# A change to a kernel

A Trainium2 kernel in raw Bass. Each change is traced through the code before it is run; then its result is given, and at the end why.

## The inputs

From the reference program:

~~~python
kernel_name = 'mk_vit_tower_d1_tok_img1024_r4_126472'
~~~

The reference program's inputs, by name, type and shape:

~~~text
x: float32 [16, 4, 128, 256]
L0_tok_w1: float32 [32, 128]
L0_tok_b1: float32 [32]
L0_tok_w2: float32 [512, 32]
L0_tok_b2: float32 [512]
L0_attn_Wq: float32 [256, 256]
L0_attn_Wk: float32 [256, 256]
L0_attn_Wv: float32 [256, 256]
L0_attn_Wo: float32 [256, 256]
L0_attn_rel_emb: float32 [32, 16]
L0_ffn_Wg: float32 [256, 8]
L0_ffn_bg: float32 [8]
L0_ffn_W1: float32 [8, 256, 1024]
L0_ffn_b1: float32 [8, 1024]
L0_ffn_W2: float32 [8, 1024, 256]
L0_ffn_b2: float32 [8, 256]
~~~

## The kernel

This version passes the check below. Parts that the changes do not touch are left out, as marked.

~~~python
from contextlib import ExitStack
import numpy as np
import concourse.bass as bass
from concourse import mybir
F32 = mybir.dt.float32
I32 = mybir.dt.int32
U32 = mybir.dt.uint32
ALU = mybir.AluOpType
ACT = mybir.ActivationFunctionType
AX = mybir.AxisListType
P = 128
B, G, S, D = 16, 4, 128, 256
DC = D // P
# ... lines 14 to 18 left out
E, H, TOPK = 8, 1024, 2
HC = H // P
BUCKETS, MAX_DIST = 32, 128
LN_EPS = 1e-5
GATE_EPS = 1e-12
NG = 4
N_TOK = B * S
# ... lines 26 to 32 stand in the diff
LROWS = (E * REGION + P) // P
FOLD = 16
META = 4
HIGHEST = 3.0e38
def relative_buckets():
    r = np.arange(-(S - 1), S)
    half, exact = BUCKETS // 2, BUCKETS // 4
    far = np.maximum(np.abs(r), 1).astype(np.float32) / np.float32(exact)
    far = np.log(far) / np.float32(np.log(MAX_DIST / exact)) * np.float32(half - exact)
    far = np.minimum(exact + far.astype(np.int32), half - 1)
    bucket = np.where(r > 0, half, 0) + np.where(np.abs(r) < exact, np.abs(r), far)
    return (np.arange(BUCKETS)[:, None] == bucket[None, :]).astype(np.float32)
def vit_layer_kernel(nc, x, tok_w1, tok_b1, tok_w2, tok_b2, Wq, Wk, Wv, Wo, rel_emb,
# ... lines 46 to 50 left out
    meta_dram = nc.dram_tensor("meta_dram", [E * REGION + P, META], F32)
    sum_dram = nc.dram_tensor("sum_dram", [N_TOK + P, D], F32)
    with ExitStack() as ctx:
        def sb(name, shape, dt=F32):
            return ctx.enter_context(nc.sbuf_tensor(name, shape, dt))
# ... lines 56 to 61 left out
        fold = sb("fold", [P, DC * H])
# ... lines 63 to 79 left out
        before = sb("before", [P, P])
        ones = sb("ones", [P, P])
# ... lines 82 to 90 left out
        mv = [sb(f"mv{i}", [P, 2]) for i in range(2)]
        ve = [sb(f"ve{i}", [P, 1]) for i in range(2)]
        rstd = [sb(f"rstd{i}", [P, 1]) for i in range(2)]
# ... lines 94 to 109 stand in the diff
        e_tiles = sb("e_tiles", [1, E])
        b1T = sb("b1T", [P, E * HC])
        c_i = sb("c_i", [1, E], I32)
# ... lines 113 to 130 left out
        padrecs = sel[:, 800:800 + LROWS * META]
# ... lines 132 to 134 left out
        xs = [fold[:, i * D:(i + 1) * D] for i in range(2)]
        ysum = fold[:, 2 * D:3 * D]
        yout = fold[:, 3 * D:4 * D]
        xsT = fold[:, 4 * D:5 * D]
        metas = sel[:, 1800:1800 + TILES * META]
        row_no = metas.bitcast(I32)
        c_ge, c_gt = (fold[0:1, 1280 + i * LATE * E:1280 + (i + 1) * LATE * E] for i in range(2))
        c_w, incl = (fold[0:1, 1648 + i * E * E:1648 + (i + 1) * E * E] for i in range(2))
        c_e, c_off, c_in, tile_no = (fold[0:1, 1776 + i * LATE:1776 + (i + 1) * LATE] for i in range(4))
        c_step, c_room = (fold[0:1, 1870 + i * E:1870 + (i + 1) * E] for i in range(2))
        taken, taken_step = fold[0:1, 1890:1890 + E + 1], fold[0:1, 1900:1900 + E]
        psS = [ps("psS0"), ps("psS1")]
        psP = [ps("psP0"), ps("psP1")]
        psQK = ps("psQK")
        psVO = ps("psVO")
        psCX = ps("psCX")
        psG = ps("psG")
        LGC, RKC = DC * S, DC * S + E
# ... lines 153 to 181 left out
        ln2, ln2_pow, xn2_out, h_out = sem("ln2"), sem("ln2_pow"), sem("xn2_out"), sem("h_out")
        x2T_ps, x2T_sb, lg_ps, lg_sb = sem("x2T_ps"), sem("x2T_sb"), sem("lg_ps"), sem("lg_sb")
        top_step = sem("top_step")
        gate_step, gate_exp, gate_exp_in = sem("gate_step"), sem("gate_exp"), sem("gate_exp_in")
        rank_ps, pos_ok, scat = sem("rank_ps"), sem("pos_ok"), sem("scat")
        cnt_step, tables_ok = sem("cnt_step"), sem("tables_ok")
# ... lines 188 to 194 left out
        LN2_N = 4
        GATE_N = 9
        MASKS_AT, COUNTED_AT = 3, 8
        def hcol(b, n=1):
            return h_all[:, bass.ds(b * D, n * D)]
        def chunks(t, n, w):
            return t.rearrange("p (n w) -> p n w", n=n, w=w)
        def over(t, n):
            return t.unsqueeze(2).to_broadcast([t.shape[0], t.shape[1], n])
        def under(t, n):
            return t.unsqueeze(1).to_broadcast([t.shape[0], n, t.shape[1]])
        def later(b, n=0):
            return not isinstance(b, int) or b > n
# ... lines 208 to 221 left out
        def _(sp):
# ... lines 223 to 230 left out
            def store_xn2(b):
                sp.wait_ge(ln2, LN2_N * (b + 1))
                sp.dma_start(xn_dram.ap()[bass.ds(b * S, S), :], xn2[:, :]).then_inc(xn2_out, 16)
                sp.dma_start(sum_dram.ap()[bass.ds(b * S, S), :], hcol(b)).then_inc(h_out, 16)
# ... lines 235 to 247 left out
            sp.wait_ge(tables_ok, 1)
            sp.wait_ge(scat, 16 * TOPK * EARLY_B)
            def load_records(j):
                row = sp.value_load(tile_row[0:1, bass.ds(j, 1)], min_val=0, max_val=E * REGION)
                sp.dma_start(metas[:, bass.ds(j * META, META)],
                             meta_dram.ap()[bass.ds(row, P), :]).then_inc(metas_in, 16)
            def load_w1(j, u):
# ... lines 255 to 257 left out
                sp.dma_start(w1c[u][:, :].rearrange("p (e c h) -> p e c h", e=1, c=DC),
                             W1[bass.ds(e, 1)].rearrange("e (c p) h -> p e c h", p=P)).then_inc(w1c_in[u], 16)
            def next_records(j):
                row = sp.value_load(tile_row[0:1, bass.ds(j, 1)], min_val=0, max_val=E * REGION)
                sp.wait_ge(metas_in, 16 * j)
                sp.dma_start(metas[:, bass.ds(j * META, META)],
                             meta_dram.ap()[bass.ds(row, P), :]).then_inc(metas_in, 16)
# ... lines 265 to 279 left out
            next_records(EARLY - 1)
            load_w1(EARLY - 2, 0)
            sp.wait_ge(tables_ok, 2)
            sp.wait_ge(scat, 16 * TOPK * B)
            next_records(EARLY)
            load_w1(EARLY - 1, 1)
            with sp.Fori(EARLY // 2, TILES // 2) as t:
# ... lines 287 to 298 left out
        def _(pool):
            pool.memset(ident[:, :], 0.0).then_inc(gp_const, 1)
            pool.memset(mirror, 0.0).then_inc(gp_const, 1)
            pool.memset(before[:, :], 1.0).then_inc(gp_const, 1)
            pool.memset(hmask[:, :], -float(HD) ** -0.5).then_inc(gp_const, 1)
            pool.memset(padrecs[:, :], 0.0).then_inc(gp_const, 1)
            pool.memset(counts[:, :], 0.0).then_inc(gp_const, 1)
# ... lines 306 to 310 left out
            pool.affine_select(out=before[:, :], in_=before[:, :], compare_op=ALU.is_gt, fill=0.0,
# ... lines 312 to 316 left out
            pool.iota(e_no[:, :], pattern=[[1, E]], base=0, channel_multiplier=0,
                      allow_small_or_imprecise_dtypes=True).then_inc(gp_const, 1)
            pool.iota(counts[0:1, 0:E], pattern=[[REGION, E]], base=0, channel_multiplier=0,
# ... lines 320 to 322 left out
            pool.iota(meta[:, :].bitcast(I32), pattern=[[S, B], [0, TOPK * META]], base=0, channel_multiplier=1) \
# ... lines 324 to 331 left out
            def rstd_of(i, ln, n, done):
                pool.wait_ge(ln, n)
                pool.wait_ge(dv_const, 1)
                pool.tensor_tensor(rstd[i][:, :], ve[i][:, :], minus_half[:, :], ALU.pow) \
                    .then_inc(done, 1)
            def scatter_records(g, a, b):
# ... lines 338 to 362 stand in the diff
                if n > 1:
                    pool.wait_ge(xpart_ok, n - 1)
                src, w = chunks(xw2[:, n * NG * G * D:(n + 1) * NG * G * D], NG, G * D), G * D // 2
                part_sums = chunks(fold, NG, w)
                while w >= FOLD:
                    dst = part_sums[:, :, 0:w] if w > FOLD else chunks(folded, B, FOLD)[:, n * NG:(n + 1) * NG]
                    i = pool.tensor_tensor(dst, src[:, :, 0:w], src[:, :, w:2 * w], ALU.add)
# ... lines 370 to 377 left out
            rstd_of(0, ln1, 3, ln1_pow)
            fold_images(2)
            step(0, late=False)
            fold_images(3)
            pool.wait_ge(xpart_ok, 3)
            pool.iota(tile_no, pattern=[[1, LATE]], base=0, channel_multiplier=0,
                      allow_small_or_imprecise_dtypes=True).then_inc(gp_late, 1)
            pool.memset(incl, 1.0).then_inc(gp_late, 1)
            pool.memset(taken, 0.0).then_inc(gp_late, 1)
# ... lines 387 to 400 stand in the diff
                    pool.wait_ge(xsT_ps, j - 1)
                own_wait(pool)
                pool.indirect_dma_start(
                    out=xs[j % 2], out_offset=None, in_=xn_dram.ap()[0:EARLY_B * S if j < EARLY else N_TOK, :],
                    in_offset=bass.IndirectOffsetOnAxis(ap=row_no[:, j * META:j * META + 1], axis=0)) \
                    .then_inc(x_gath[j % 2], 16)
            def scatter(j):
                pool.wait_ge(y_sb, j + 2)
                own_wait(pool)
                pool.indirect_dma_start(
                    out=sum_dram.ap()[0:EARLY_B * S if j < EARLY else N_TOK + P, :],
                    out_offset=bass.IndirectOffsetOnAxis(ap=row_no[:, j * META + 2:j * META + 3], axis=0),
                    in_=yout, in_offset=None, compute_op=ALU.add).then_inc(y_scat, 16)
# ... lines 414 to 421 stand in the diff
                    pool.wait_ge(xn2_out, 16 * B)
# ... lines 423 to 430 stand in the diff
        def _(act):
            act.dma_start(rel_hot_s, rel_hot).then_inc(relemb_in, 16)
            act.dma_start(rel_emb_s, rel_emb).then_inc(relemb_in, 16)
            act.dma_start(tok_w1_raw, tok_w1).then_inc(small_in, 16)
            act.dma_start(chunks(tok_w2_raw, G, TOKH), tok_w2.rearrange("(c g) h -> c g h", g=G)) \
                .then_inc(small_in, 16)
            act.dma_start(tb1[:, :], tok_b1.unsqueeze(1)).then_inc(small_in, 16)
            act.dma_start(tb2[:, :], tok_b2.rearrange("(c g) -> c g", g=G)).then_inc(small_in, 16)
            act.dma_start(b1_raw, b1.rearrange("e (c p) -> (e c) p", p=P)).then_inc(small_in, 16)
            act.dma_start(chunks(wg_s[:, :], DC, E), Wg.rearrange("(c p) e -> p c e", p=P)) \
# ... lines 441 to 443 left out
            act.copy(rel_rows, psG[0:HEADS, 0:NREL]).then_inc(rel_sb, 1)
# ... lines 445 to 447 left out
            act.dma_start(chunks(rel_mirror[:, :], HEADS, S),
                          bass.AP(rel_dram, 0, [(1, P), (NREL + 1, HEADS), (1, S)])) \
                .then_inc(rel_in, 16)
            def select_hidden(n, a, b):
                act.wait_ge(tokh_ps, n + 1)
                act.activation(tokh[:, a:b], psG[0:TOKH, 256 + a:256 + b], ACT.Gelu_apprx_tanh,
                               bias=tb1[:, 0:1], scale=1.0 / D).then_inc(tokh_sb, 1)
            def select_exps(n, a, b):
                act.wait_ge(tl_step, 6 * n + 3)
                act.activation(part(te, a, b), part(tl, a, b), ACT.Exp).then_inc(te_sb, 1)
            def first_group(b):
                act.wait_ge(tl_step, 6 if isinstance(b, int) and b < NG else 12)
                act.activation(hcol(b), xw2[:, bass.ds(b * (G * D), D)], ACT.Copy,
                               scale=tsel[:, bass.ds(b, 1)]).then_inc(tok_first, 1)
            def cxT_evac(b):
                act.wait_ge(cxT_ps, b + 1)
                if later(b):
# ... lines 465 to 467 left out
                lo = 0 if later(b, 1) else DC * S
                hi = DC * S if isinstance(b, int) and b >= B else 2 * DC * S
                act.copy(cxT[:, lo:hi], psCX[:, lo:hi]).then_inc(cxT_sb, 1)
            def qk_evac(b):
                act.wait_ge(qk_ps, b + 1)
                if later(b):
# ... lines 474 to 482 left out
            def exp(b, u, c):
                act.wait_ge(s_min, NCH * b + c + 1)
                if c == 0 and later(b, 1):
                    act.wait_ge(s_rcp, b - 1)
                own_wait(act)
                for n in range(CH):
# ... lines 489 to 491 left out
                    i = act.activation(blk, blk, ACT.Exp, bias=smin[:, k:k + 1], scale=-1.0,
                                       accum_out=ssum[:, k:k + 1])
                i.then_inc(s_exp, 1)
            def v_evac(b):
                act.wait_ge(v_ps, b + 1)
                if later(b):
                    act.wait_ge(pv_ps, NCH * b)
                if later(b, 1):
                    act.wait_ge(h2_sb, b - 1)
                act.copy(v_s[:, :], psVO[:, 0:D]).then_inc(v_sb, 1)
            def x2T_evac(b):
# ... lines 503 to 505 left out
                act.copy(x2T[:, :], psG[:, 0:DC * S]).then_inc(x2T_sb, 1)
            def step(i, u, front=True, back=True, late=True, nxt=True, batch=None):
                if nxt:
                    first_group(i + 1)
                if back:
                    exp(i - 1, 1 - u, 2)
                if front:
                    qk_evac(i)
                if back:
                    pT_evac(i - 1, 0)
                    pT_evac(i - 1, 1)
                    exp(i - 1, 1 - u, 3)
                if batch is not None:
                    gate_exps(batch)
                if back:
                    pT_evac(i - 1, 2)
                    pT_evac(i - 1, 3)
                if front:
                    exp(i, u, 0)
                if late:
                    x2T_evac(i - 2)
                if front:
                    exp(i, u, 1)
                if back or nxt:
                    cxT_evac(i + 1)
                if front:
# ... lines 532 to 538 stand in the diff
            cxT_evac(0)
            step(0, 0, back=False, late=False)
            step(1, 1, late=False)
# ... lines 542 to 558 stand in the diff
            hidden_ps = (psS, psP)
            def hidden_activation(j, u):
                e = act.value_load(tile_e[0:1, bass.ds(j, 1)], min_val=0, max_val=E - 1)
                if later(j, 1):
                    act.wait_ge(y_ps, j)
                for c in range(HC):
                    if c % 4 == 0:
                        act.wait_ge(hid_ps, 2 * j + c // 4 + 1)
                    i = act.activation(hT[u][:, c * P:(c + 1) * P],
                                       hidden_ps[u][c // 4][:, c % 4 * P:(c % 4 + 1) * P],
                                       ACT.Gelu, bias=b1T[:, bass.ds(e * HC + c, 1)])
                    if c % 4 == 3:
                        i.then_inc(hT_sb, 1)
            hidden_activation(0, 0)
            hidden_activation(1, 1)
# ... lines 574 to 581 stand in the diff
                    hidden_activation(2 * t + u, u)
            act.wait_ge(tables_ok, 2)
            with act.Fori(EARLY // 2, TILES // 2) as t:
# ... lines 585 to 588 left out
        def _(pe):
            pe.sem_inc(y_ps, 1)
            pe.wait_ge(relemb_in, 16 * 2)
            pe.matmul(psG[0:HEADS, 0:NREL], rel_emb_s, rel_hot_s, start=True, stop=True).then_inc(rel_ps, 1)
# ... lines 593 to 613 left out
            def select_hiddens(n, a, b):
                pe.wait_ge(xsum_ok, n + 1)
                pe.wait_ge(rel_sb, 1)
                pe.matmul(psG[0:TOKH, 256 + a:256 + b], w1T_tok[:, :], xsum[:, a:b], start=True, stop=True) \
                    .then_inc(tokh_ps, 1)
            def select_logits(n, a, b):
                pe.wait_ge(tokh_sb, n + 1)
                for g in range(G):
                    i = pe.matmul(psG[:, 288 + g * B + a:288 + g * B + b], w2T_tok[:, g * P:(g + 1) * P],
                                  tokh[:, a:b], start=True, stop=True)
                i.then_inc(tl_ps, 1)
            def turn_both(b):
                if later(b, 1):
# ... lines 627 to 629 left out
                if not (isinstance(b, int) and b >= B):
                    pe.wait_ge(ln1, LN1_N * (b + 1))
                    if later(b):
# ... lines 633 to 637 left out
            def project_qk(b):
                pe.wait_ge(cxT_sb, b + 1)
                if later(b):
# ... lines 641 to 667 left out
            def context(b, u, c):
                pe.wait_ge(s_exp, NCH * b + c + 1)
                if c >= 2 or later(b):
# ... lines 671 to 686 left out
            def out_project(b):
                pe.wait_ge(cxT_sb, b + 3)
                pe.wait_ge(v_sb, min(b + 2, B) if isinstance(b, int) else b + 2)
                if later(b):
# ... lines 691 to 695 left out
            def turn_xn2(b, batch):
                pe.wait_ge(ln2, LN2_N * (b + 1))
                if isinstance(b, int) and b == 0:
                    pe.wait_ge(tl_step, 1)
                else:
                    pe.wait_ge(lg_sb, b)
                if isinstance(b, int) and b == 1:
                    pe.wait_ge(tl_step, 7)
                if batch is not None:
                    pe.wait_ge(gate_step, GATE_N * batch + COUNTED_AT)
                for c in range(DC):
                    i = pe.transpose(psG[:, c * S:(c + 1) * S], xn2[:, c * P:(c + 1) * P], ident[:, :])
                i.then_inc(x2T_ps, 1)
            def gate_logits(b):
                pe.wait_ge(x2T_sb, b + 1)
                for c in range(DC):
                    i = pe.matmul(psG[:, LGC:LGC + E], x2T[:, c * S:(c + 1) * S], wg_s[:, c * E:(c + 1) * E],
                                  start=(c == 0), stop=(c == DC - 1))
                i.then_inc(lg_ps, 1)
# ... lines 715 to 725 stand in the diff
                    project_qk(i)
                if back:
                    context(i - 1, 1 - u, 0)
                    context(i - 1, 1 - u, 1)
                if late:
                    out_project(i - 2)
# ... lines 732 to 738 stand in the diff
                    values(i - 1, 1)
                if front:
                    scores(i, 0)
                if back:
                    context(i - 1, 1 - u, 3)
                    values(i - 1, 2)
                if front:
                    scores(i, 1)
                if back:
                    values(i - 1, 3)
                if late:
                    turn_xn2(i - 2, batch)
                if front:
                    scores(i, 2)
                if back or nxt:
                    turn_both(i + 1)
                if front:
                    scores(i, 3)
                if late:
                    gate_logits(i - 2)
# ... lines 759 to 761 left out
            step(0, 0, back=False, late=False)
            step(1, 1, late=False)
            select_hiddens(1, NG, B)
            pe.wait_ge(tokh_sb, 2)
# ... lines 766 to 782 stand in the diff
                for c in range(DC):
                    i = pe.transpose(psQK[:, c * P:(c + 1) * P], xs[u][:, c * P:(c + 1) * P], ident[:, :])
                i.then_inc(xsT_ps, 1)
            hidden_ps = (psS, psP)
            def hidden(j, u, k):
                pe.wait_ge(xsT_sb, j + 1)
                pe.wait_ge(w1c_in[u], 16 * (k + 1))
                if later(j, 1):
# ... lines 791 to 798 left out
            def second(j, u, e):
                pe.wait_ge(hT_sb, 2 * j + 2)
                pe.wait_ge(y_step, j + 1)
                if not later(j):
                    pe.wait_ge(h2_sb, B)
                for c in range(HC):
                    i = pe.matmul(psVO[:, 0:D], hT[u][:, c * P:(c + 1) * P],
                                  xw2[:, bass.ds(e * (HC * D) + c * D, D)],
                                  start=(c == 0), stop=(c == HC - 1))
                i.then_inc(y_ps, 1)
            def expert(j):
                return pe.value_load(tile_e[0:1, bass.ds(j, 1)], min_val=0, max_val=E - 1)
            pe.wait_ge(w2_in, 16 * E)
            pe.wait_ge(tables_ok, 1)
            def tile(j, u, k, nxt=True):
                e = expert(j - 1)
                hidden(j, u, k)
                if nxt:
                    turn_xs(j + 1, 1 - u, k + u)
                second(j - 1, 1 - u, e)
            turn_xs(0, 0, 0)
            hidden(0, 0, 0)
# ... lines 821 to 833 stand in the diff
                tile(2 * t + 2, 0, t + 1)
            pe.wait_ge(tables_ok, 2)
            with pe.Fori(EARLY // 2, TILES // 2 - 1) as t:
# ... lines 837 to 839 left out
            tile(TILES - 1, 0, TILES // 2, nxt=False)
            second(TILES - 1, 0, expert(TILES - 1))
        @block.vector
        def _(dve):
# ... lines 844 to 846 left out
            dve.memset(ones[:, :], 1.0).then_inc(dv_const, 1)
# ... lines 848 to 850 left out
            dve.tensor_scalar(chunks(padrecs.bitcast(I32), LROWS, META)[:, :, 2:3], pad_slot.unsqueeze(2),
                              float(N_TOK), None, ALU.add).then_inc(pad_ok, 1)
# ... lines 853 to 861 left out
            dve.tensor_reduce(xsum[:, 0:NG], chunks(xw2[:, 0:NG * G * D], NG, G * D), AX.X, ALU.add) \
                .then_inc(xsum_ok, 1)
            for c in range(NCH):
                dve.wait_ge(rel_ps, c + 2)
                dve.tensor_scalar(relb[:, c * 512:(c + 1) * 512], (psS + psP)[c][:, :], -1.0, None,
                                  ALU.mult).then_inc(rel_sb, 1)
            def select_weights(n, a, b):
# ... lines 869 to 872 left out
                dve.tensor_tensor(tl_v, part(psG[:, 288:288 + G * B], a, b), over(tb2[:, :], b - a), ALU.add) \
                    .then_inc(tl_step, 1)
                dve.wait_ge(tl_step, k + 1)
                dve.tensor_reduce(tmx[:, a:b], by_image(tl_v), AX.X, ALU.max).then_inc(tl_step, 1)
                dve.wait_ge(tl_step, k + 2)
                dve.tensor_tensor(tl_v, tl_v, under(tmx[:, a:b], G), ALU.subtract).then_inc(tl_step, 1)
                dve.wait_ge(te_sb, n + 1)
                dve.tensor_reduce(tsm[:, a:b], by_image(te_v), AX.X, ALU.add).then_inc(tl_step, 1)
                dve.wait_ge(tl_step, k + 4)
                dve.reciprocal(trc[:, a:b], tsm[:, a:b]).then_inc(tl_step, 1)
                dve.wait_ge(tl_step, k + 5)
                dve.tensor_tensor(ts_v, te_v, under(trc[:, a:b], G), ALU.mult).then_inc(tl_step, 1)
                dve.wait_ge(tl_step, k + 6)
            def norm_stats(i, src, sm, n):
# ... lines 887 to 892 left out
                dve.tensor_scalar(ve[i][:, :], mv[i][:, 1:2], LN_EPS, None, ALU.add).then_inc(sm, 1)
# ... lines 894 to 897 left out
            def select_groups(b, done=None):
                dve.wait_ge(tok_first, b + 1)
                for g in range(1, G):
# ... lines 901 to 906 left out
                    dve.scalar_tensor_tensor(out=hcol(b), in0=xw2[:, bass.ds(b * (G * D) + g * D, D)],
                                             scalar=tsel[:, bass.ds(b + g * B, 1)], in1=hcol(b),
                                             op0=ALU.mult, op1=ALU.add).then_inc(tok_acc, 1)
# ... lines 910 to 917 left out
            def biased(b, u, c):
# ... lines 919 to 924 left out
                for n in range(CH):
                    h = c * CH + n
                    i = dve.tensor_tensor_reduce(
                        prob[u % 2][:, h * S:(h + 1) * S], psS[c % 2][:, n * S:(n + 1) * S],
                        relb[:, h * S:(h + 1) * S], 1.0, HIGHEST, ALU.add, ALU.min,
                        smin[:, HEADS * (u % 2) + h:HEADS * (u % 2) + h + 1])
                i.then_inc(s_min, 1)
            def reciprocals(b, u):
                dve.wait_ge(s_exp, NCH * (b + 1))
                if later(b):
                    dve.wait_ge(ctx_ok, b)
                dve.reciprocal(srcp[:, :], ssum[:, HEADS * u:HEADS * (u + 1)]).then_inc(s_rcp, 1)
            def normalise(b):
                dve.wait_ge(s_rcp, b + 1)
                dve.wait_ge(pv_ps, NCH * (b + 1))
                if later(b):
                    dve.wait_ge(cxT_ps, b + 2)
                dve.tensor_tensor(chunks(ctx_n[:, :], HEADS, HD), chunks(psCX[:, 0:D], HEADS, HD),
                                  over(srcp[:, :], HD), ALU.mult).then_inc(ctx_ok, 1)
            def residual(b):
                dve.wait_ge(o_ps, b + 1)
                dve.wait_ge(v_ps, min(b + 3, B) if isinstance(b, int) else b + 3)
                dve.tensor_tensor(hcol(b), hcol(b), psVO[:, D:2 * D], ALU.add).then_inc(h2_sb, 1)
                dve.wait_ge(h2_sb, b + 1)
                norm_stats(1, hcol(b), ln2, LN2_N * b)
            def second_norm(b):
# ... lines 951 to 953 left out
                norm_out(1, hcol(b), ln2, ln2_pow, b, xn2[:, :])
            def keep_logits(b):
                dve.wait_ge(lg_ps, b + 1)
                dve.tensor_tensor(lg_all[:, bass.ds(b * E, E)], psG[:, LGC:LGC + E], bg_s[:, :], ALU.add) \
                    .then_inc(lg_sb, 1)
            def top_two(b, s):
                dve.wait_ge(lg_sb, b + 1)
                dve.max(out=top8[:, s * E:(s + 1) * E], in_=lg_all[:, bass.ds(b * E, E)]).then_inc(top_step, 1)
            def top_index(b, s):
# ... lines 963 to 1005 stand in the diff
                elif done is not None:
                    top_two(*done)
                    top_index(*done)
                if gate is not None:
                    gate_inputs(gate)
                if front:
                    mask_keys(dve, i, 0)
                    if not later(i, 2):
                        mask_keys(dve, i, 1)
                if late:
                    residual(i - 2)
                if nxt:
                    first_norm(i + 1)
                if place is not None:
                    rows(place)
                if back:
                    reciprocals(i - 1, 1 - u)
                if late:
                    second_norm(i - 2)
                if gate is not None:
                    masks(gate)
                if front:
                    biased(i, u, 0)
                    biased(i, u, 1)
                if gate is not None:
                    gates(gate)
                if back:
                    normalise(i - 1)
                if front:
                    biased(i, u, 2)
                    biased(i, u, 3)
                if late:
                    keep_logits(i - 2)
# ... lines 1039 to 1041 left out
            step(0, 0, back=False, late=False)
            step(1, 1, late=False)
            dve.wait_ge(xpart_ok, B // NG - 1)
            dve.tensor_reduce(xsum[:, NG:B], chunks(folded, B, FOLD)[:, NG:B], AX.X, ALU.add) \
# ... lines 1046 to 1058 stand in the diff
                n[0] += 1
                dve.wait_ge(cnt_step, n[0])
            te_ = lambda t, a, b: t[:, 0:a * b].rearrange("p (a b) -> p a b", a=a, b=b)
            def tile_table(at, tiles, rounding, late):
                then(dve.tensor_scalar(c_i[:, :], counts[0:1, 0:E], float(rounding), None, ALU.add))
                then(dve.tensor_scalar(c_i[:, :], c_i[:, :], 7, None, ALU.arith_shift_right))
                then(dve.tensor_tensor(c_t[:, :], c_i[:, :], e_tiles[:, :], ALU.subtract))
                if late:
                    then(dve.tensor_tensor(c_t[:, :], c_t[:, :], taken[:, 0:E], ALU.subtract))
                then(dve.tensor_tensor(te_(c_w, E, E), te_(incl, E, E), under(c_t[:, :], E), ALU.mult))
                dve.tensor_scalar(c_step[:, :], c_t[:, :], -1.0, float(ROW_TILES), ALU.mult, ALU.add)
                then(dve.tensor_reduce(c_end[:, :], te_(c_w, E, E), AX.X, ALU.add))
                if late:
                    then(dve.tensor_tensor(c_step[:, :], c_step[:, :], taken_step[:, :], ALU.add))
                then(dve.tensor_tensor(te_(c_ge, tiles, E), over(tile_no[:, 0:tiles], E), under(c_end[:, :], tiles),
                                       ALU.is_ge))
                then(dve.tensor_tensor(te_(c_gt, tiles, E), te_(c_ge, tiles, E), under(c_step[:, :], tiles),
                                       ALU.mult))
                dve.tensor_reduce(c_e[:, 0:tiles], te_(c_ge, tiles, E), AX.X, ALU.add)
                then(dve.tensor_reduce(c_off[:, 0:tiles], te_(c_gt, tiles, E), AX.X, ALU.add))
                dve.tensor_scalar(tile_e[:, at:at + tiles], c_e[:, 0:tiles], float(E - 1), None, ALU.min)
                then(dve.tensor_tensor(c_in[:, 0:tiles], tile_no[:, 0:tiles], c_off[:, 0:tiles], ALU.add))
                if late:
                    then(dve.tensor_scalar(c_in[:, 0:tiles], c_in[:, 0:tiles], taken[:, 0:1], float(E * ROW_TILES),
                                           ALU.add, ALU.min))
                dve.tensor_scalar(tile_row[:, at:at + tiles], c_in[:, 0:tiles], float(P), None, ALU.mult) \
                    .then_inc(tables_ok, 1)
            def tiles_taken():
                then(dve.tensor_tensor(c_room[:, :], c_t[:, :], c_end[:, :], ALU.subtract))
# ... lines 1088 to 1101 stand in the diff
                if later(j):
                    dve.wait_ge(hid_ps, 2 * j)
                dve.tensor_copy(xsT, psQK[:, 0:D]).then_inc(xsT_sb, 1)
            def result(j, e):
                dve.wait_ge(y_ps, j + 2)
                dve.wait_ge(y_sb, j + 1)
                dve.tensor_tensor(ysum, psVO[:, 0:D], relb[:, bass.ds(e * D, D)], ALU.add).then_inc(y_step, 1)
# ... lines 1109 to 1111 left out
                dve.tensor_scalar(yout, ysum, metas[:, bass.ds(j * META + 1, 1)], None, ALU.mult) \
                    .then_inc(y_sb, 1)
            def expert(j):
# ... lines 1115 to 1147 stand in the diff
                xs_evac(j + 1)
                result(j - 1, expert(j - 1))
            for j in range(TILES - 2, TILES):
# ... lines 1151 to 1167 left out
~~~

## The check

Each version is built for the chip and then run in the instruction-level simulator with its race detector on. The run must end, and the outputs must be finite and agree with the reference within bounds. A version can fail by a data race, a semaphore race, a deadlock, NaN or inf, wrong values, a read of memory that it has not written, or a refusal by the build. The simulator fills memory that was never written with NaN and refuses most reads of bytes that still belong to an earlier tile.

## Change 1, to the kernel above

~~~diff
--- before.py
+++ after.py
@@ -26,7 +26,9 @@
 SLOTS = N_TOK * TOPK
 TILES = SLOTS // P + E - 1
 REGION = N_TOK + P
-EARLY_B = 3 * (B // 4)
+BATCHES = ((0, 4), (4, 4), (8, 2), (10, 6))
+NB = max(n for _, n in BATCHES)
+EARLY_B = BATCHES[-1][0]
 EARLY = (EARLY_B * S * TOPK - E * (P - 1)) // P
 LATE = TILES - EARLY
 ROW_TILES = REGION // P
@@ -94,16 +96,16 @@
         wg_s = sb("wg_s", [P, DC * E])
         bg_s = sb("bg_s", [P, E])
         lg_all = sb("lg_all", [P, B * E])
-        top8 = sb("top8", [P, NG * E])
-        index8 = sb("index8", [P, NG * E], U32)
-        picked = sb("picked", [P, NG * TOPK])
-        hot = sb("hot", [P, NG * TOPK * E])
-        at_row = sb("at_row", [P, NG * TOPK * E])
-        below = sb("below", [P, NG])
-        second_e = sb("second_e", [P, NG])
-        gate_sum = sb("gate_sum", [P, NG])
-        counts = sb("counts", [P, (NG + 1) * E])
-        pos_f = sb("pos_f", [P, NG * TOPK])
+        top8 = sb("top8", [P, NB * E])
+        index8 = sb("index8", [P, NB * E], U32)
+        picked = sb("picked", [P, NB * TOPK])
+        hot = sb("hot", [P, NB * TOPK * E])
+        at_row = sb("at_row", [P, NB * TOPK * E])
+        below = sb("below", [P, NB])
+        second_e = sb("second_e", [P, NB])
+        gate_sum = sb("gate_sum", [P, NB])
+        counts = sb("counts", [P, (NB + 1) * E])
+        pos_f = sb("pos_f", [P, NB * TOPK])
         pos = sb("pos", [P, B * TOPK], I32)
         meta = sb("meta", [P, B * TOPK * META])
         e_no = sb("e_no", [P, E])
@@ -338,25 +340,24 @@
                 pool.wait_ge(pos_ok, g + 1)
                 pool.wait_ge(pad_out, 16)
                 own_wait(pool)
-                for i in range(g * NG * TOPK + a, g * NG * TOPK + b):
+                for i in range(BATCHES[g][0] * TOPK + a, BATCHES[g][0] * TOPK + b):
                     pool.indirect_dma_start(
                         out=meta_dram.ap()[:, :],
                         out_offset=bass.IndirectOffsetOnAxis(ap=pos[:, i:i + 1], axis=0),
                         in_=meta[:, i * META:(i + 1) * META], in_offset=None).then_inc(scat, 16)
-            def step(i, front=True, late=True, nxt=True, batch=None, half=0):
+            def step(i, nxt=True, late=True):
                 if nxt:
                     rstd_of(0, ln1, LN1_N * (i + 1) + 3, ln1_pow)
-                if front and later(i, 2):
+                if later(i, 2):
                     mask_keys(pool, i, 1)
                 if late:
                     rstd_of(1, ln2, LN2_N * (i - 2) + 3, ln2_pow)
-                if batch is not None:
-                    scatter_records(batch, half * NG, (half + 1) * NG)
-            def group(g):
-                step(g * NG + 6)
-                step(g * NG + 7)
-                step(g * NG + 8, batch=g, half=0)
-                step(g * NG + 9, batch=g, half=1)
+                for g, (first, n) in enumerate(BATCHES[:-1]):
+                    half = i - (first + n + 4)
+                    if n * TOPK > 4 and 0 <= half < 2:
+                        scatter_records(g, half * n, (half + 1) * n)
+                    elif n * TOPK == 4 and half == 0:
+                        scatter_records(g, 0, n * TOPK)
             fold_steps = [0]
             def fold_images(n):
                 pool.wait_ge(x_in[n], 16 * NG)
@@ -387,14 +388,9 @@
             pool.wait_ge(gp_late, 3)
             pool.affine_select(out=incl, in_=incl, compare_op=ALU.is_ge, fill=0.0, base=0,
                                pattern=[[1, E], [-1, E]], channel_multiplier=0).then_inc(gp_late, 1)
-            for i in range(1, NG + 2):
+            for i in range(1, B - 1):
                 step(i, late=i > 1)
-            for g in range(B // NG - 2):
-                group(g)
-            step(B - 2)
             step(B - 1, nxt=False)
-            scatter_records(B // NG - 2, 0, NG * TOPK)
-            rstd_of(1, ln2, LN2_N * (B - 2) + 3, ln2_pow)
             def gather(j):
                 pool.wait_ge(metas_in, 16 * (j + 1))
                 if j > 1:
@@ -414,8 +410,9 @@
             pool.wait_ge(xn2_out, 16 * EARLY_B)
             gather(0)
             gather(1)
+            rstd_of(1, ln2, LN2_N * (B - 2) + 3, ln2_pow)
+            gather(2)
             rstd_of(1, ln2, LN2_N * (B - 1) + 3, ln2_pow)
-            gather(2)
             pool.wait_ge(h_out, 16 * (B - 1))
             for j in range(3, TILES):
                 if j == EARLY:
@@ -423,8 +420,8 @@
                     pool.wait_ge(h_out, 16 * (B + 1))
                 gather(j)
                 scatter(j - 3)
-                if 8 <= j < 12:
-                    scatter_records(B // NG - 1, (j - 8) * TOPK, (j - 7) * TOPK)
+                if 6 <= j < 10:
+                    scatter_records(len(BATCHES) - 1, (j - 6) * 3, (j - 5) * 3)
             for j in range(TILES - 3, TILES):
                 scatter(j)
         @block.scalar
@@ -532,7 +529,8 @@
                     v_evac(i)
             def gate_exps(g):
                 act.wait_ge(gate_exp_in, g + 1)
-                act.activation(second_e[:, :], below[:, :], ACT.Exp).then_inc(gate_exp, 1)
+                n = BATCHES[g][1]
+                act.activation(second_e[:, 0:n], below[:, 0:n], ACT.Exp).then_inc(gate_exp, 1)
             select_hidden(0, 0, NG)
             select_exps(0, 0, NG)
             first_group(0)
@@ -542,17 +540,11 @@
             select_hidden(1, NG, B)
             step(2, 0)
             select_exps(1, NG, B)
-            for i in range(3, NG + 2):
-                step(i, i % 2)
-            def group(g, last=False):
-                step(g * NG + 6, 0, batch=g)
-                step(g * NG + 7, 1, nxt=not last)
-                step(g * NG + 8, 0, front=not last, nxt=not last)
-                if not last:
-                    step(g * NG + 9, 1)
-            with act.Fori(0, B // NG - 2) as g:
-                group(g)
-            group(B // NG - 2, last=True)
+            gated = {first + n + 2: g for g, (first, n) in enumerate(BATCHES[:-1])}
+            for i in range(3, B - 1):
+                step(i, i % 2, batch=gated.get(i))
+            step(B - 1, 1, nxt=False, batch=gated.get(B - 1))
+            step(B, 0, front=False, nxt=False)
             act.wait_ge(pv_ps, NCH * B)
             act.activation(pT[0][:, 0:1], minus_half[:, :], ACT.Gelu)
             act.wait_ge(tables_ok, 1)
@@ -574,8 +566,8 @@
             x2T_evac(B - 1)
             hidden_activation(2, 0)
             hidden_activation(3, 1)
+            gate_exps(len(BATCHES) - 1)
             hidden_activation(4, 0)
-            gate_exps(B // NG - 1)
             hidden_activation(5, 1)
             with act.Fori(3, EARLY // 2) as t:
                 for u in range(2):
@@ -715,11 +707,12 @@
             def ranks(g, last):
                 pe.wait_ge(gate_step, GATE_N * g + MASKS_AT)
                 pe.wait_ge(lg_sb, last)
-                pe.matmul(psG[:, RKC:RKC + (NG + 1) * E], ones[:, :], counts[:, :], start=True, stop=False)
-                for n in range(1, NG + 1):
-                    pe.matmul(psG[:, RKC + n * E:RKC + (NG + 1) * E], ones[:, :], counts[:, 0:(NG + 1 - n) * E],
+                n = BATCHES[g][1]
+                pe.matmul(psG[:, RKC:RKC + (n + 1) * E], ones[:, :], counts[:, 0:(n + 1) * E], start=True, stop=False)
+                for k in range(1, n + 1):
+                    pe.matmul(psG[:, RKC + k * E:RKC + (n + 1) * E], ones[:, :], counts[:, 0:(n + 1 - k) * E],
                               start=False, stop=False)
-                pe.matmul(psG[:, RKC:RKC + NG * E], before[:, :], counts[:, E:(NG + 1) * E],
+                pe.matmul(psG[:, RKC:RKC + n * E], before[:, :], counts[:, E:(n + 1) * E],
                           start=False, stop=True).then_inc(rank_ps, 1)
             def step(i, u, front=True, back=True, late=True, nxt=True, batch=None):
                 if front:
@@ -732,7 +725,7 @@
                 if front:
                     project_v(i)
                 if batch is not None:
-                    ranks(batch, batch * NG + 5)
+                    ranks(batch, i - 2)
                 if back:
                     values(i - 1, 0)
                     context(i - 1, 1 - u, 2)
@@ -766,17 +759,11 @@
             step(2, 0)
             pe.wait_ge(lg_sb, 1)
             select_logits(1, NG, B)
-            for i in range(3, NG + 2):
-                step(i, i % 2)
-            def group(g, last=False):
-                step(g * NG + 6, 0)
-                step(g * NG + 7, 1, nxt=not last, batch=g)
-                step(g * NG + 8, 0, front=not last, nxt=not last)
-                if not last:
-                    step(g * NG + 9, 1)
-            with pe.Fori(0, B // NG - 2) as g:
-                group(g)
-            group(B // NG - 2, last=True)
+            placed = {first + n + 3: g for g, (first, n) in enumerate(BATCHES[:-1])}
+            for i in range(3, B - 1):
+                step(i, i % 2, batch=placed.get(i))
+            step(B - 1, 1, nxt=False, batch=placed.get(B - 1))
+            step(B, 0, front=False, nxt=False)
             def turn_xs(j, u, k):
                 pe.wait_ge(x_gath[u], 16 * (k + 1))
                 pe.wait_ge(xsT_sb, j)
@@ -821,13 +808,13 @@
             out_project(B - 1)
             turn_xs(1, 1, 0)
             tile(1, 1, 0)
+            turn_xn2(B - 1, None)
             tile(2, 0, 1)
-            turn_xn2(B - 1, None)
+            gate_logits(B - 1)
             tile(3, 1, 1)
-            gate_logits(B - 1)
+            ranks(len(BATCHES) - 1, B)
             tile(4, 0, 2)
             tile(5, 1, 2)
-            ranks(B // NG - 1, B)
             tile(6, 0, 3)
             with pe.Fori(3, EARLY // 2) as t:
                 tile(2 * t + 1, 1, t)
@@ -963,43 +950,49 @@
                 dve.wait_ge(top_step, 2 * b + 1)
                 dve.max_index(out=index8[:, s * E:(s + 1) * E], in_max=top8[:, s * E:(s + 1) * E],
                               in_values=lg_all[:, bass.ds(b * E, E)]).then_inc(top_step, 1)
-            hot_v = hot[:, :].rearrange("p (n k e) -> p n k e", n=NG, k=TOPK)
+            def top_views(g):
+                n = BATCHES[g][1]
+                return n, hot[:, 0:n * TOPK * E].rearrange("p (n k e) -> p n k e", n=n, k=TOPK)
             def gate_inputs(g):
-                dve.wait_ge(top_step, 2 * NG * (g + 1))
-                tops = chunks(top8[:, :], NG, E)
-                dve.tensor_tensor(below[:, :].unsqueeze(2), tops[:, :, 1:2], tops[:, :, 0:1], ALU.subtract) \
+                first, n = BATCHES[g]
+                dve.wait_ge(top_step, 2 * (first + n))
+                tops = chunks(top8[:, 0:n * E], n, E)
+                dve.tensor_tensor(below[:, 0:n].unsqueeze(2), tops[:, :, 1:2], tops[:, :, 0:1], ALU.subtract) \
                     .then_inc(gate_exp_in, 1)
-                dve.tensor_copy(chunks(picked[:, :], NG, TOPK), chunks(index8[:, :], NG, E)[:, :, 0:TOPK]) \
+                dve.tensor_copy(chunks(picked[:, 0:n * TOPK], n, TOPK), chunks(index8[:, 0:n * E], n, E)[:, :, 0:TOPK]) \
                     .then_inc(gate_step, 1)
             def masks(g):
+                n, hot_v = top_views(g)
                 dve.wait_ge(gate_step, GATE_N * g + 1)
-                dve.tensor_tensor(chunks(hot[:, :], NG * TOPK, E), under(e_no[:, :], NG * TOPK),
-                                  over(picked[:, :], E), ALU.is_equal).then_inc(gate_step, 1)
+                dve.tensor_tensor(chunks(hot[:, 0:n * TOPK * E], n * TOPK, E), under(e_no[:, :], n * TOPK),
+                                  over(picked[:, 0:n * TOPK], E), ALU.is_equal).then_inc(gate_step, 1)
                 dve.wait_ge(gate_step, GATE_N * g + 2)
-                dve.tensor_tensor(chunks(counts[:, E:(NG + 1) * E], NG, E), hot_v[:, :, 0], hot_v[:, :, 1],
+                dve.tensor_tensor(chunks(counts[:, E:(n + 1) * E], n, E), hot_v[:, :, 0], hot_v[:, :, 1],
                                   ALU.add).then_inc(gate_step, 1)
             def gates(g):
+                first, n = BATCHES[g]
                 dve.wait_ge(gate_exp, g + 1)
                 dve.wait_ge(gate_step, GATE_N * g + 3)
-                dve.tensor_scalar(gate_sum[:, :], second_e[:, :], 1.0, GATE_EPS, ALU.add, ALU.max) \
+                dve.tensor_scalar(gate_sum[:, 0:n], second_e[:, 0:n], 1.0, GATE_EPS, ALU.add, ALU.max) \
                     .then_inc(gate_step, 1)
                 dve.wait_ge(gate_step, GATE_N * g + 4)
-                rec = meta[:, bass.ds(g * (NG * TOPK * META), NG * TOPK * META)] \
-                    .rearrange("p (n k w) -> p n k w", n=NG, k=TOPK)
-                dve.reciprocal(rec[:, :, 0, 1], gate_sum[:, :]).then_inc(gate_step, 1)
+                rec = meta[:, first * TOPK * META:(first + n) * TOPK * META] \
+                    .rearrange("p (n k w) -> p n k w", n=n, k=TOPK)
+                dve.reciprocal(rec[:, :, 0, 1], gate_sum[:, 0:n]).then_inc(gate_step, 1)
                 dve.wait_ge(gate_step, GATE_N * g + 5)
-                dve.tensor_tensor(rec[:, :, 1, 1], second_e[:, :], rec[:, :, 0, 1], ALU.mult).then_inc(gate_step, 1)
+                dve.tensor_tensor(rec[:, :, 1, 1], second_e[:, 0:n], rec[:, :, 0, 1], ALU.mult).then_inc(gate_step, 1)
             def rows(g):
+                first, (n, hot_v) = BATCHES[g][0], top_views(g)
                 dve.wait_ge(rank_ps, g + 1)
-                ranks_v = chunks(psG[:, RKC:RKC + NG * E], NG, E).unsqueeze(2).to_broadcast([P, NG, TOPK, E])
-                dve.tensor_tensor(at_row[:, :].rearrange("p (n k e) -> p n k e", n=NG, k=TOPK),
+                ranks_v = chunks(psG[:, RKC:RKC + n * E], n, E).unsqueeze(2).to_broadcast([P, n, TOPK, E])
+                dve.tensor_tensor(at_row[:, 0:n * TOPK * E].rearrange("p (n k e) -> p n k e", n=n, k=TOPK),
                                   ranks_v, hot_v, ALU.mult).then_inc(gate_step, 1)
-                dve.tensor_copy(counts[0:1, 0:E], psG[0:1, RKC + NG * E:RKC + (NG + 1) * E]).then_inc(gate_step, 1)
+                dve.tensor_copy(counts[0:1, 0:E], psG[0:1, RKC + n * E:RKC + (n + 1) * E]).then_inc(gate_step, 1)
                 dve.wait_ge(gate_step, GATE_N * g + COUNTED_AT)
-                dve.tensor_reduce(pos_f[:, :], chunks(at_row[:, :], NG * TOPK, E), AX.X, ALU.add) \
+                dve.tensor_reduce(pos_f[:, 0:n * TOPK], chunks(at_row[:, 0:n * TOPK * E], n * TOPK, E), AX.X, ALU.add) \
                     .then_inc(gate_step, 1)
                 dve.wait_ge(gate_step, GATE_N * (g + 1))
-                dve.tensor_copy(pos[:, bass.ds(g * (NG * TOPK), NG * TOPK)], pos_f[:, :]).then_inc(pos_ok, 1)
+                dve.tensor_copy(pos[:, first * TOPK:(first + n) * TOPK], pos_f[:, 0:n * TOPK]).then_inc(pos_ok, 1)
             def step(i, u, front=True, back=True, late=True, nxt=True, done=None, gate=None, place=None):
                 if nxt:
                     select_groups(i + 1, done)
@@ -1046,13 +1039,14 @@
                 .then_inc(xsum_ok, 1)
             step(2, 0)
             select_weights(1, NG, B)
-            for i in range(3, NG + 2):
-                step(i, i % 2, done=(i - 3, i - 3))
-            def group(g):
-                step(g * NG + 6, 0, done=(g * NG + 3, 3), gate=g)
-                step(g * NG + 7, 1, done=(g * NG + 4, 0), place=g)
-                step(g * NG + 8, 0, done=(g * NG + 5, 1))
-                step(g * NG + 9, 1, done=(g * NG + 6, 2))
+            gated = {first + n + 2: g for g, (first, n) in enumerate(BATCHES[:-1])}
+            placed = {first + n + 3: g for g, (first, n) in enumerate(BATCHES[:-1])}
+            def slot(b):
+                return b - max(first for first, n in BATCHES if first <= b)
+            def image_step(i, **parts):
+                step(i, i % 2, done=(i - 3, slot(i - 3)), gate=gated.get(i), place=placed.get(i), **parts)
+            for i in range(3, B - 1):
+                image_step(i)
             n = [0]
             def then(ins):
                 ins.then_inc(cnt_step, 1)
@@ -1088,14 +1082,10 @@
                 then(dve.tensor_scalar(c_room[:, :], c_room[:, :], float(EARLY), 0.0, ALU.add, ALU.max))
                 then(dve.tensor_tensor(taken[:, 0:E], c_room[:, :], c_t[:, :], ALU.min))
                 then(dve.tensor_tensor(taken_step[:, :], taken[:, 1:E + 1], taken[:, 0:E], ALU.subtract))
-            for g in range(B // NG - 2):
-                group(g)
-            g = B // NG - 2
-            step(B - 2, 0, done=(B - 5, 3), gate=g)
-            step(B - 1, 1, nxt=False, done=(B - 4, 0), place=g)
             dve.wait_ge(gp_late, 4)
             tile_table(0, EARLY, 0, False)
-            step(B, 0, front=False, nxt=False, done=(B - 3, 1))
+            image_step(B - 1, nxt=False)
+            image_step(B, front=False, nxt=False)
             tiles_taken()
             def xs_evac(j):
                 dve.wait_ge(xsT_ps, j + 1)
@@ -1115,33 +1105,34 @@
                 return dve.value_load(tile_e[0:1, bass.ds(j, 1)], min_val=0, max_val=E - 1)
             dve.wait_ge(tables_ok, 1)
             dve.wait_ge(b2_in, 16)
+            last = len(BATCHES) - 1
             xs_evac(0)
-            top_two(B - 2, 2)
+            top_two(B - 2, slot(B - 2))
             residual(B - 1)
-            top_index(B - 2, 2)
+            top_index(B - 2, slot(B - 2))
             xs_evac(1)
             second_norm(B - 1)
             xs_evac(2)
             result(0, expert(0))
             xs_evac(3)
             result(1, expert(1))
+            keep_logits(B - 1)
+            top_two(B - 1, slot(B - 1))
+            top_index(B - 1, slot(B - 1))
+            gate_inputs(last)
             xs_evac(4)
+            masks(last)
             result(2, expert(2))
-            keep_logits(B - 1)
-            top_two(B - 1, NG - 1)
-            top_index(B - 1, NG - 1)
-            gate_inputs(B // NG - 1)
+            rows(last)
+            gates(last)
             xs_evac(5)
-            masks(B // NG - 1)
             result(3, expert(3))
+            tile_table(EARLY, LATE, P - 1, True)
+            dve.wait_ge(tables_ok, 2)
             xs_evac(6)
-            gates(B // NG - 1)
             result(4, expert(4))
-            rows(B // NG - 1)
             xs_evac(7)
             result(5, expert(5))
-            tile_table(EARLY, LATE, P - 1, True)
-            dve.wait_ge(tables_ok, 2)
             xs_evac(8)
             result(6, expert(6))
             with dve.Fori(8, TILES - 1) as j:
~~~

### Trace

1. Hunks in order.
- Constants: `BATCHES` (0,4),(4,4),(8,2),(10,6); `NB`=6; `EARLY_B` 12→10. `EARLY`=(2560−1016)//128=12 (was 16), `TILES`=32+7=39, `LATE`=27 (was 23).
- Gate buffers (`top8`, `hot`, `counts`, …) sized by `NB`.
- Pool: `scatter_records` indices, unrolled `step`, last `rstd_of` calls moved around `gather(2)`, final scatters at j=6..9, three each.
- ACT: `gate_exps` sliced, loop unrolled, last call moved before `hidden_activation(4)`.
- PE: `ranks` widths, unrolled steps, tail `turn_xn2`/`gate_logits`/`ranks` earlier.
- DVE: gate functions sliced by n, early `tile_table` before the step for image 15, tail reordered around `masks`, `rows`, `gates`.

2. Space and PSUM widths. Each added image costs about 63 words, so two cost about 0.5 KiB per partition; the total cannot be formed from the printed lines. Batch 3 ranks use psG columns `RKC`=264 to 264+56=320, below 512. The selection logits at 288..351 share those columns, but only before image 3's step on PE, long before batch 3.

3. Scratch offsets that depend on `LATE`, which the diff does not touch. With 23, `c_ge`/`c_gt` ended at 1280+2·184=1648, exactly where `c_w` begins. With 27, `c_gt` is 1496..1711 and covers `c_w` 1648..1711. Does that hurt? `c_w` is reduced into `c_end` through `then` before `c_gt` is written, so its content is dead by then. `tile_no` is 1776+81=1857..1883, while `c_step` is 1870..1877 and `c_room` 1878..1885. So `tile_no[13..20]` is overwritten by `c_step` and `tile_no[21..26]` by `c_room`. The early table reads only `tile_no[0:12]`, 1857..1868, and stays right. The late table reads `tile_no[:, 0:27]` and would get wrong tiles: a values fault, if the late table is reached.

4. Main loops on DVE. Batch 0 is gated at step 6, where `done` is image 3: `top_step` reaches 8, as `gate_inputs` wants. Batch 1 is gated at 10 and batch 2 at 12, with image 9 done there: 20 = 2·(8+2). Placements are at 7, 11, 13. Slots: image 10 takes slot 0 at step 13, after batch 2's top values were read at 12. Does `masks(2)` at 12 overwrite `counts` that PE still reads? `rows(1)` at step 11 waited `rank_ps` 2, so those matmuls are finished.

5. PE in the main loops. `ranks(batch, i - 2)` at 13 waits `lg_sb` ≥ 11, met by `keep_logits(10)` in DVE step 12. `turn_xn2(11, 2)` waits `gate_step` ≥ 26; `gates(2)` in DVE step 12 and `rows(2)` in step 13 bring it there. No cycle shows.

6. Pool scatters. Batch 0: halves at i=8,9; batch 1 at 12,13; batch 2, with n·TOPK=4, whole at 14. Total 20 scatters, 320 increments, equal to `16 * TOPK * EARLY_B`. Batch 3: 4·3=12 records, j=6..9, before j=12 where late tiles begin. SP's full-count wait follows `next_records(EARLY - 1)`, so records up to tile 11 are requested first.

7. Early table before step 15. It reads `counts[0:1, 0:E]` written by `rows(2)` at step 13, whose `GATE_N * g + COUNTED_AT` wait covers that write. Its scratch lies above fold word 1280, clear of `xs` and `xsT`.

8. DVE tail up to the last batch. `xs_evac(0)`, top of 14 in slot 4, residual, `xs_evac(1)`, `second_norm(15)`: this needs the Pool's last `rstd_of`, now after `gather(2)`. That gather wants `metas_in` 48 and `xsT_ps` 1, and PE gives the latter with `turn_xs(0, …)`. PE then runs `turn_xn2(15)` after `tile(1)`, `tile(2)`, and `gate_logits(15)`. `keep_logits(15)` sits after `result(1)`, which needs `second(1)` inside `tile(2)`, so it can proceed. `gate_inputs(3)` waits `top_step` 32, which is met.

9. Last batch's counts on `gate_step`. Each batch makes nine increments: `gate_inputs` 1, `masks` 2, `gates` 3, `rows` 3. After batches 0..2 the value is 27. In the main steps `gates` runs in step i and `rows` in step i+1, so `rows` starts at six. The new tail reads `masks(last)`, `result(2, …)`, `rows(last)`, `gates(last)`. After `gate_inputs` it is 28, after `masks` 30. `rows(3)` passes `rank_ps` ≥ 4 once PE's `ranks` after `tile(3)` has run, and issues `at_row` (31) and the `counts` copy (32). Then comes `dve.wait_ge(gate_step, GATE_N * g + COUNTED_AT)` = 27+8 = 35.

10. Can 35 be reached? The three missing increments are those of `gates(last)`, behind this wait on the same DVE stream. The Trainium skill's page on the architecture gives each engine its own instruction stream and program counter; DVE goes through its stream in order, so `gates` cannot overtake the wait. Every printed increment of `gate_step` is in these four DVE functions. The previous tail ran `gates` before `rows` and so met the 35.

11. Consequence. DVE stops at 32. `pos_ok` never reaches 4, `result(3)` is never issued, and Pool's `scatter(3)` waits for `y_sb` 5 for ever. PE's later tiles and ACT stall behind them.

12. Ranking. The stuck wait is on every schedule and comes before the late `tile_table`, so the `tile_no` overlap of step 3 is never reached. No race or bad read appeared earlier in the printed lines. The forecast is a deadlock at `rows(last)`.

Verdict before the run: it deadlocks (chance of passing: 2 in 100).

### Result

The version deadlocked.

~~~text
DeadlockException: Deadlock detected!
simulate(): machine quiescent with 7 timeline(s) still parked — deadlock:
  Core 0: DVE waits for an instruction of its own.
  The program has branches, so an instruction said to be still to come may never run.
  Core 0: DVE is stuck at I-7195 (TensorReduce, kernel.py:992): gate_step (Sem161) is 32 and must be >= 35. DVE I-7195 (TensorReduce, kernel.py:992) would add 1, but DVE is stuck at it; 3 more instructions would add to it.
  Core 0: SP is stuck at I-7475 (FusedRegOps, just before kernel.py:260): hid_ps (Sem176) is 10 and must be >= 12. PE I-4925 (Matmult, kernel.py:781) would add 1, but comes 8 instructions after I-4917, where PE is stuck; 15 more instructions would add to it.
  Core 0: ACT is stuck at I-7544 (FusedRegOps, just before kernel.py:559): hid_ps (Sem176) is 10 and must be >= 11. PE I-4925 (Matmult, kernel.py:781) would add 1, but comes 8 instructions after I-4917, where PE is stuck; 15 more instructions would add to it.
  Core 0: PL is stuck at I-918 (EventSemaphore, just before kernel.py:406): y_sb (Sem180) is 4 and must be >= 5. DVE I-7228 (TensorScalarPtr, kernel.py:1102) would add 1, but comes 15 instructions after I-7195, where DVE is stuck; 6 more instructions would add to it.
  Core 0: PE is stuck at I-4917 (EventSemaphore, just before kernel.py:781): xsT_sb (Sem175) is 5 and must be >= 6. DVE I-7207 (TensorCopy, kernel.py:1094) would add 1, but comes 7 instructions after I-7195, where DVE is stuck; 4 more instructions would add to it.
~~~

## Trying a fix

Steps 9 to 11 found this deadlock: DVE holds `gate_step` at 32 against 35 because `rows(last)` stands before the three increments of `gates(last)`. A repair puts `gates(last)` first. Step 3's overlap of `tile_no` with `c_step` and `c_room` is hidden behind it and is mended too.

~~~diff
--- before.py
+++ after.py
@@ -144,6 +144,6 @@
         c_w, incl = (fold[0:1, 1648 + i * E * E:1648 + (i + 1) * E * E] for i in range(2))
         c_e, c_off, c_in, tile_no = (fold[0:1, 1776 + i * LATE:1776 + (i + 1) * LATE] for i in range(4))
-        c_step, c_room = (fold[0:1, 1870 + i * E:1870 + (i + 1) * E] for i in range(2))
-        taken, taken_step = fold[0:1, 1890:1890 + E + 1], fold[0:1, 1900:1900 + E]
+        c_step, c_room = (fold[0:1, 1890 + i * E:1890 + (i + 1) * E] for i in range(2))
+        taken, taken_step = fold[0:1, 1910:1910 + E + 1], fold[0:1, 1920:1920 + E]
         psS = [ps("psS0"), ps("psS1")]
         psP = [ps("psP0"), ps("psP1")]
@@ -1124,6 +1124,6 @@
             masks(last)
             result(2, expert(2))
+            gates(last)
             rows(last)
-            gates(last)
             xs_evac(5)
             result(3, expert(3))
~~~

With `gates(last)` first, `gate_step` reaches 33 before `rows(last)` and 35 at its wait. `gate_exps` follows `hidden_activation(3)`, which needs nothing behind that point of DVE. `tile_no` ends at 1884, and the moved scratch spans 1890 to 1928 of 2048 words. The risks are a left-out view of `fold` there, and the late table and SP loop with `EARLY` 12, which have not yet run. These weigh less than the evidence for the repair. Chance of passing: 82 in 100.

The patched version passed the check.

The patched version passed, so the new order clears the deadlock, and with the late table in use the outputs agreed within bounds; it was not run on a chip. The patch cures the deadlock, by the printed offsets it also removes the overlap of `tile_no`, and it gives up only the placing of `rows(last)` ahead of `gates(last)`. No run tested the scratch move alone. The offsets remain literals: `c_w` at 1648 still lies under `c_gt`, which step 3 found harmless. The offsets could be derived from `LATE`.

## Why change 1 failed

A wait inside a call is met only by increments issued earlier on its own stream or by another engine. The rule rests on the code's semaphore counts and on the Trainium skill's architecture page, cited in step 10. Before the change `gates` ran before `rows` in the tail, and `LATE` of 23 kept `tile_no` below `c_step`. A chip would hang as well (not run): no other engine increments `gate_step` in the printed code.

The trace in hindsight. The forecast was right, for the right cause. Steps 9 and 10 decided it, and step 11's stall of the Pool also showed.

Step 3's second fault was not reached in the failing run. With `LATE` 27, all of `tile_no[13..26]` is overwritten before the late table reads it; the wrong values that would follow were never run. The patched version keeps `tile_no` at 1857..1883 and starts `c_step` at 1890, and it passed.

Step 10's claim that every increment lies in four functions covers printed lines only; the message's count of three more agrees.

To carry over. When calls that share one cumulative semaphore are reordered on one engine, recount the semaphore at each wait inside them, and check that every increment it needs is issued earlier on that stream or by another engine. When a derived constant such as `LATE` grows, also recompute literal scratch offsets sized for its old value.
